# A change to a kernel

A Trainium2 kernel in raw Bass. Each change is traced through the code before it is run; then its result is given, and at the end why.

## The inputs

The reference program's inputs, by name, type and shape:

~~~text
x: float32 [4, 256, 256]
ctx_2048: float32 [4, 256, 256]
itok_BxS_0_1023: int32 [4, 256]
g_xattn: float32 [1]
g_ffn: float32 [1]
L0_xattn_W_kvc: float32 [256, 64]
L0_xattn_W_dq: float32 [256, 96]
L0_xattn_W_uq: float32 [96, 2048]
L0_xattn_W_qr: float32 [96, 1024]
L0_xattn_W_uk: float32 [64, 2048]
L0_xattn_W_kr: float32 [64, 64]
L0_xattn_W_uv: float32 [64, 2048]
L0_xattn_W_o: float32 [2048, 256]
L0_ffn_w1: float32 [1024, 256]
L0_ffn_b1: float32 [1024]
L0_ffn_ln_g: float32 [1024]
L0_ffn_ln_b: float32 [1024]
L0_ffn_w2: float32 [256, 1024]
L0_ffn_b2: float32 [256]
~~~

## The kernel

This version passes the check below. Parts that the changes do not touch are left out, as marked.

~~~python
from contextlib import ExitStack
import numpy as np
import concourse.bass as bass
from concourse import mybir
B, S, D = 4, 256, 256
H, HD, R = 16, 128, 64
KVC, QC = 64, 96
INNER = 1024
LOOKBACK = 8
P = 128
TILES = S // P
DC = D // P
IC = INNER // P
PAIRS = H // 2
GROUP = 4
STEPS = H // GROUP
F = B * TILES
N = F * STEPS
AHEAD = 2
SCALE = float(1.0 / np.sqrt(np.float32(HD + R)))
NEG = -1e30
# ... lines 22 to 24 left out
EYE, IOTA, COS, SIN, CONSTS = 0, P, P + S, P + 3 * S, P + 4 * S
def shape_constants():
    half = R // 2
    freq = (np.float32(1.0) / np.float32(10000.0) ** (np.arange(half, dtype=np.float32) / np.float32(half)))
    ang = np.arange(S, dtype=np.float32)[None, :] * freq.astype(np.float32)[:, None]
    cos, sin = np.cos(ang).astype(np.float32), np.sin(ang).astype(np.float32)
    one = np.ones((KVC, S), np.float32)
    c = np.zeros((P, CONSTS), np.float32)
    c[:, EYE:EYE + P] = np.eye(P, dtype=np.float32)
    c[:, IOTA:IOTA + S] = np.arange(S, dtype=np.float32)[None, :] + LOOKBACK / 2
    c[:, COS:COS + S] = np.concatenate([one, cos, cos])
    c[:, COS + S:COS + 2 * S] = np.concatenate([cos, cos, one])
    c[:, SIN:SIN + S] = np.concatenate([-sin, sin, -sin, sin])
    return c
def build(nc, x, ctx_kv, itok, g_xattn, g_ffn, W_kvc, W_dq, W_uq, W_qr, W_uk, W_kr, W_uv, W_o,
          w1, b1, ln_g, ln_b, w2, b2, consts, out):
    fp32, bf16, i32 = mybir.dt.float32, mybir.dt.bfloat16, mybir.dt.int32
    ALU, ACT, AX = mybir.AluOpType, mybir.ActivationFunctionType, mybir.AxisListType
    KT = S // P
    with ExitStack() as stack:
        def sb(name, shape, dt=fp32):
            return stack.enter_context(nc.sbuf_tensor(name, shape, dt))
        def ps(name, shape, dt=fp32):
            return stack.enter_context(nc.psum_tensor(name, shape, dt))
        def sem(name):
            return stack.enter_context(nc.semaphore(name))
        x_all = sb("x_all", [P, F, D])
        ctx_all = sb("ctx_all", [P, F, D])
# ... lines 53 to 62 stand in the diff
        w2_sb = sb("w2_sb", [P, DC, INNER])
        b1_bc = sb("b1_bc", [P, INNER])
        g_bc = sb("g_bc", [P, INNER])
        lb_bc = sb("lb_bc", [P, INNER])
        b2_bc = sb("b2_bc", [P, D])
        gates = sb("gates", [P, 2])
        wuk = wuk_wuv[0:KVC, :, :]
        wuqT = sb("wuqT", [HD, 2, 4, QC])
        wukT = sb("wukT", [HD, 2, 4, KVC])
# ... lines 72 to 79 stand in the diff
        w1q = sb("w1q", [P, IC * D], bf16)
        w2q = sb("w2q", [P, DC * INNER], bf16)
        eye_b = sb("eye_b", [P, P], bf16)
        ones = sb("ones", [P, P])
        half_neg = sb("half_neg", [P, F])
        eps = sb("eps", [P, F])
        inv_inner = sb("inv_inner", [P, 1])
# ... lines 87 to 103 stand in the diff
        a_mv = sb("a_mv", [P, F, 2])
# ... lines 105 to 111 stand in the diff
        turned = sb("turned", [P, 2, S])
        prob = prob_room[:, :].rearrange("p (n h s) -> p n h s", n=2, h=GROUP)
        probT = probT_room[:, :].rearrange("p (n t h s) -> p n t h s", n=2, t=KT, h=GROUP)
        neg_max = sb("neg_max", [P, 2, GROUP])
        rsum = sb("rsum", [P, 2, GROUP])
        lat = sb("lat", [P, 2, GROUP, KVC])
        latT = sb("latT", [P, PAIRS, P])
# ... lines 119 to 122 left out
        xqT = sb("xqT", [P, DC, P], bf16)
# ... lines 124 to 136 left out
            return x_small[:, i:i + 1]
        def hs(i):
            return h_small[:, i:i + 1]
        bank_pair = ps("bank_pair", [P, 512])
        bank_swap = ps("bank_swap", [P, 512])
        bank_score = ps("bank_score", [P, 2, 512])
        bank_prob = ps("bank_prob", [P, 512])
# ... lines 144 to 150 stand in the diff
        mask_made = sem("mask_made")
        far_ready = sem("far_ready")
        far_turned = sem("far_turned")
# ... lines 154 to 159 stand in the diff
        xn_ready = sem("xn_ready")
        xT_ready = sem("xT_ready")
        xT_copied = sem("xT_copied")
        cT_ready = sem("cT_ready")
        cT_copied = sem("cT_copied")
        qc_ready = sem("qc_ready")
        qc_copied = sem("qc_copied")
        kvc_ready = sem("kvc_ready")
        kvc_copied = sem("kvc_copied")
        kvk_ready = sem("kvk_ready")
        kvk_copied = sem("kvk_copied")
# ... lines 171 to 183 left out
        pair_ready = sem("pair_ready")
        pair_turned = sem("pair_turned")
        pair_half = sem("pair_half")
        pair_done = sem("pair_done")
# ... lines 188 to 221 left out
        eye = cst[:, EYE:EYE + P]
        iota = cst[:, IOTA:IOTA + S]
        cos_tab = cst[:, COS:COS + 2 * S].rearrange("p (e s) -> p e s", e=2)
        sin_tab = cst[:, SIN:SIN + S]
# ... lines 226 to 233 left out
        def choose(eng, main):
# ... lines 235 to 238 left out
            with eng.Else():
                main(KT)
        LEAD = 3
        def run_tiles(eng, body, before=lambda f: None):
# ... lines 243 to 246 left out
            with eng.Fori(LEAD, F - 1) as f:
                before(f)
                body(f)
            for f in range(F - 1, F + LEAD):
                before(f)
                body(f)
        def there(f, lag):
            return not known(f) or 0 <= f - lag < F
# ... lines 255 to 260 stand in the diff
            def load(dst, src, name):
                sp.dma_start(dst, src).then_inc(in_sems[name], 16)
            x_v = x.rearrange("b (t p) d -> p (b t) d", p=P)
# ... lines 264 to 274 stand in the diff
            out_v = out.rearrange("b (t p) d -> (b t) p d", p=P)
            with sp.Fori(0, F) as f:
                sp.wait_ge(y_done, f + 1)
                sp.dma_start(out_v[bass.ds(f, 1), :, :].rearrange("o p d -> p (o d)"), y[:, :]).then_inc(out_stored, 16)
            sp.wait_ge(out_stored, 16 * F)
# ... lines 280 to 315 stand in the diff
            for k in range(AHEAD):
                add_rope_step(0, k)
            links = {"base": 0, "n": 0}
            def link(ins):
                links["n"] += 1
                ins.then_inc(pool_link, 1)
                pool.wait_ge(pool_link, links["base"] + links["n"])
            def small(dst, a, b, op):
                return nc.gpsimd.tensor_tensor(dst, a, b, op)
            pow_half, eps1 = half_neg[:, 0:1], eps[:, 0:1]
            def feed_forward(f, k):
                if k == 1 and there(f, 3):
                    pool.wait_ge(h_sumsq, f - 2)
                    link(small(hs(MS), hs(SQ), inv_inner[:, :], ALU.mult))
                    link(small(hs(MS), hs(MS), eps1, ALU.add))
                    small(hs(RRMS), hs(MS), pow_half, ALU.pow).then_inc(h_rrms, 1)
                if k == 2 and there(f, 1):
                    pool.wait_ge(x_moments, f)
                    link(small(xs(VAR), x_mv[:, 1:2], eps1, ALU.add))
                    small(xs(RSTD), xs(VAR), pow_half, ALU.pow).then_inc(x_rstd, 1)
                    pool.wait_ge(x_rstd, f)
                    link(small(xs(SQ), xs(RSTD), xs(RSTD), ALU.mult))
                    link(small(xs(MS), xs(SQ), x_mv[:, 1:2], ALU.mult))
                    link(small(xs(MS), xs(MS), eps1, ALU.add))
                    small(xs(RRMS), xs(MS), pow_half, ALU.pow).then_inc(x_rrms, 1)
                if k == 3 and there(f, 2):
                    pool.wait_ge(h_moments, f - 1)
                    link(small(hs(VAR), h_mv[:, 1:2], eps1, ALU.add))
                    small(hs(RSTD), hs(VAR), pow_half, ALU.pow).then_inc(h_rstd, 1)
            LINKS = 7
            def before(f):
# ... lines 347 to 349 left out
                if known(f):
                    if f == F - 1:
                        links["base"], links["n"] = links["start"] + (F - 1 - LEAD) * LINKS, 0
# ... lines 353 to 357 left out
                        add_rope_step(*ahead(f, k))
                    feed_forward(f, k)
                assert known(f) or links["n"] == LINKS, links["n"]
            run_tiles(pool, body, before)
        @block.scalar
        def _(act):
            def load(dst, src, name):
# ... lines 365 to 397 stand in the diff
                    act.wait_ge(fold_ready, i - 1)
# ... lines 399 to 404 stand in the diff
                    nc.scalar.copy(wuvT[:, 8 * k:8 * k + 8, :],
                                   bank_ff[:, k, :].rearrange("p (h c) -> p h c", h=8)).then_inc(wuvT_copied, 1)
                if known(f) and f == 1:
                    act.wait_ge(wqT_ready, k + 1)
                    src = bank_ff[:, 1, :].bitcast(bf16)
                    dst = w1T[:, k, :] if k < 2 else w2T[:, 4 * (k - 2):4 * (k - 1), :]
                    if k >= 2:
                        src = src.rearrange("p (c n) -> p c n", c=4)
                    nc.scalar.copy(dst, src).then_inc(wqT_copied, 1)
            def feed_forward_start(f, k):
                if k == 0 and there(f, 2):
                    act.wait_ge(xqT_ready, f - 1)
                    nc.scalar.activation(xqT[:, :, :], bank_ff[:, 1, 0:D].rearrange("p (c s) -> p c s", c=DC),
                                         ACT.Copy, bias=-MAGIC).then_inc(xqT_copied, 1)
                if k == 3 and there(f, 3):
                    copy_h(f, 1)
            def copy_h(f, r):
                act.wait_ge(hqT_ready, 2 * (f - 3) + r + 1)
                nc.scalar.activation(hqT[:, 4 * r:4 * r + 4, :], bank_ff[:, 1 - r, :].rearrange("p (c s) -> p c s", c=4),
                                     ACT.Copy, bias=-MAGIC).then_inc(hqT_copied, 1)
# ... lines 425 to 432 left out
            def sum_squares(f):
                act.wait_ge(h_ready, f - 2)
                nc.scalar.activation(junk[:, :], h[:, :], ACT.Square, accum_out=hs(SQ)).then_inc(h_sumsq, 1)
            def copy_latT(f, k):
# ... lines 437 to 440 left out
                nc.scalar.copy(latT[:, 2 * k:2 * k + 2, :],
                               bank_lat[:, 0:2 * P].rearrange("p (j s) -> p j s", j=2)).then_inc(latT_copied, 1)
            def copy_probT(f, k, kts):
# ... lines 444 to 446 left out
                for kt in range(kts):
                    act.wait_ge(probT_ready, n * kts + kt + 1)
                    nc.scalar.copy(probT[:, k % 2, kt, :, :],
                                   bank_prob[:, :].rearrange("p (h s) -> p h s", h=GROUP)).then_inc(probT_copied, 1)
            def exponentials(f, k, kts):
# ... lines 452 to 456 left out
                for j in range(GROUP):
                    last = nc.scalar.activation(prob[:, k % 2, j, 0:kts * P], src[:, j, :], ACT.Exp,
                                                bias=neg_max[:, k % 2, j:j + 1])
                last.then_inc(exp_done, 1)
            def main(kts):
                def body(f):
                    for k in range(STEPS):
# ... lines 464 to 470 left out
                        if not known(f) or f < F:
                            exponentials(f, k, kts)
                        prepare(f, k)
                        feed_forward_end(f, k)
                run_tiles(act, body)
            choose(act, main)
# ... lines 477 to 533 stand in the diff
                for j in range(4):
                    nc.tensor.transpose(bank_score[:, 0, j * QC:(j + 1) * QC], wuq[:, 4 * i + j, :], eye[0:QC, 0:QC])
                    last = nc.tensor.transpose(bank_score[:, 1, j * KVC:(j + 1) * KVC], wuk[:, 4 * i + j, :], eye[0:KVC, 0:KVC])
                last.then_inc(wt_ready, 1)
            transpose_weights(0)
            for i in range(H // 4):
                if i + 1 < H // 4:
                    transpose_weights(i + 1)
                pe.wait_ge(wt_copied, i + 1)
                if i:
                    pe.wait_ge(fold_copied, i)
                for j in range(4):
                    last = nc.tensor.matmul(bank_prob[0:QC, j * KVC:(j + 1) * KVC], wuqT[:, i % 2, j, :], wukT[:, i % 2, j, :],
# ... lines 547 to 553 stand in the diff
                pe.wait_ge(pair_turned, s)
                src = qcT[:, bass.ds(f * P, P)]
                for j in range(2):
                    for e in range(2):
                        nc.tensor.matmul(bank_pair[:, (2 * j + e) * P:(2 * j + e + 1) * P], wcat[:, 2 * k + j, e, :], src,
                                         start=True, stop=True)
                for j in range(2):
                    last = nc.tensor.matmul(bank_swap[:, j * P:(j + 1) * P], wswap[:, 2 * k + j, :], src, start=True, stop=True)
                last.then_inc(pair_ready, 1)
            pe.wait_ge(wcopies, 1)
            pe.wait_ge(fold_copied, H // 4)
            for k in range(AHEAD):
                project(0, k)
            def prepare_mid(f, k):
                if known(f) and f == 0 and k == 0:
                    pe.wait_ge(in_sems["wuv"], 16)
                    pe.wait_ge(wide_ready, 1)
                    for i in range(H // 8):
                        for j in range(8):
                            last = nc.tensor.transpose(bank_ff[:, i, j * KVC:(j + 1) * KVC], wuk_wuv[KVC:P, 8 * i + j, :],
                                                       eye[KVC:P, KVC:P])
                        last.then_inc(wuvT_ready, 1)
            def prepare_end(f, k):
                if known(f) and f == 0:
                    if k == 1:
                        pe.wait_ge(in_sems["wo"], 16)
                        pe.wait_ge(wuvT_copied, 2)
                    if k in (1, 2):
                        for i in (2 * k - 2, 2 * k - 1):
                            if i >= 2:
                                pe.wait_ge(m_copied, i - 1)
                            for j in range(4):
                                hh = 4 * i + j
                                last = nc.tensor.matmul(bank_ff[(j % 2) * KVC:(j % 2 + 1) * KVC, i % 2, (j // 2) * D:(j // 2 + 1) * D],
                                                        wuvT[:, hh, :], wo[:, hh, :], start=True, stop=True)
                            last.then_inc(m_ready, 1)
                    if k == 3:
                        pe.wait_ge(wabs_ready, 1)
                        pe.wait_ge(m_copied, H // 4)
                        nc.tensor.matmul(bank_ff[:, 1, 0:2], ones[:, :], wabs[:, :], start=True, stop=True).then_inc(wtot_ready, 1)
            def transpose_ternary(f, k):
                if known(f) and f == 1:
# ... lines 596 to 598 left out
                    dst = bank_ff[:, 1, :].bitcast(bf16)
                    for j in range(8):
# ... lines 601 to 605 left out
                        last = nc.tensor.transpose(dst[:, j * P:(j + 1) * P], src, eye_b[:, :])
                    last.then_inc(wqT_ready, 1)
            def scores(f, k, kts):
# ... lines 609 to 612 left out
                pe.wait_ge(pair_done, B + n + 1)
                per = GROUP // kts
                b = f // TILES
                for i in range(kts):
                    bank = bank_score[:, k % 2 if kts == 1 else i, :]
                    nc.tensor.matmul(bank.rearrange("p (h s) -> p h s", h=per), eye_b[:, :],
                                     mask[:, bass.ds(f, 1), 0:kts * P].broadcast_to([P, per, kts * P]),
                                     start=True, stop=False, skip_group_check=True)
                    for j in range(per):
                        hh = per * i + j
                        last = nc.tensor.matmul(bank[:, j * kts * P:(j + 1) * kts * P],
                                                qcat[:, k, hh // 2, hh % 2, :], kcat[:, b, hh % 2, 0:kts * P],
                                                start=False, stop=(j == per - 1), skip_group_check=True)
                last.then_inc(score_ready, 1)
            def transpose_probs(f, k, kts):
                n = step_no(f, k)
                pe.wait_ge(exp_done, n + 1)
                for kt in range(kts):
                    if not (known(n) and n * kts + kt == 0):
                        pe.wait_ge(probT_copied, n * kts + kt)
                    for j in range(GROUP):
                        last = nc.tensor.transpose(bank_prob[:, j * P:(j + 1) * P], prob[:, k % 2, j, kt * P:(kt + 1) * P], eye)
                    last.then_inc(probT_ready, 1)
            def values(f, k, kts):
                n = step_no(f, k)
                b = f // TILES
# ... lines 639 to 641 left out
                for j in range(GROUP):
                    for kt in range(kts):
                        last = nc.tensor.matmul(bank_lat[:, j * (KVC + 1):(j + 1) * (KVC + 1)], probT[:, k % 2, kt, j, :],
                                                kvc1[:, b * KT + kt, :], start=(kt == 0), stop=(kt == kts - 1))
                last.then_inc(lat_ready, 1)
            def transpose_lat(f, k):
                pe.wait_ge(lat_done, step_no(f, k) + 1)
                for j in range(2):
                    last = nc.tensor.transpose(bank_lat[:, j * P:(j + 1) * P],
                                               lat[:, k % 2, 2 * j:2 * j + 2, :].rearrange("p h c -> p (h c)"), eye)
                last.then_inc(latT_ready, 1)
            def attn_out(c):
                pe.wait_ge(latT_copied, (c + 1) * STEPS)
                if known(c) and c == 0:
                    pe.wait_ge(m_copied, H // 4)
                else:
                    pe.wait_ge(z_done, c)
                for j in range(PAIRS):
                    last = nc.tensor.matmul(bank_ff[:, 0, 0:D], latT[:, j, :], m_sb[:, j, :],
                                            start=(j == 0), stop=(j == PAIRS - 1))
                last.then_inc(attn_ready, 1)
            def transpose_x(c):
# ... lines 664 to 666 left out
                for j in range(DC):
                    last = nc.tensor.transpose(bank_ff[:, 1, j * P:(j + 1) * P], xl[:, j * P:(j + 1) * P], eye)
                last.then_inc(xqT_ready, 1)
            def up(c):
# ... lines 671 to 673 left out
                for half in range(2):
                    for j in range(DC):
                        last = nc.tensor.matmul(bank_ff[:, half, :], xqT[:, j, :], w1T[:, j, half * 512:(half + 1) * 512],
                                                start=(j == 0), stop=(j == DC - 1))
                last.then_inc(up_ready, 1)
            def transpose_h(c, r, f):
                if r:
                    if there(f, 1):
                        pe.wait_ge(x1_done, f)
                    else:
                        pe.wait_ge(z_done, c + 1 if c + 1 == F else c + 2)
                else:
                    pe.wait_ge(hq_ready, c + 1)
                    pe.wait_ge(z_done, F if known(c) and c + 2 > F else c + 2)
                for j in range(4):
                    last = nc.tensor.transpose(bank_ff[:, 1 - r, j * P:(j + 1) * P], h[:, (4 * r + j) * P:(4 * r + j + 1) * P], eye)
                last.then_inc(hqT_ready, 1)
            def down(c):
                pe.wait_ge(hqT_copied, 2 * c + 2)
                for j in range(IC):
                    last = nc.tensor.matmul(bank_ff[:, 0, 0:D], hqT[:, j, :], w2T[:, j, :], start=(j == 0), stop=(j == IC - 1))
# ... lines 695 to 709 left out
            def main(kts):
                def body(f):
                    for k in range(STEPS):
# ... lines 713 to 715 left out
                        if not known(f) or f < F:
# ... lines 717 to 736 left out
        def _(dve):
            links = {"base": 0, "n": 0}
            def link(ins):
                links["n"] += 1
                ins.then_inc(dve_link, 1)
                dve.wait_ge(dve_link, links["base"] + links["n"])
# ... lines 743 to 746 left out
            nc.vector.memset(kvc1[:, :, KVC:KVC + 1], 1.0)
            dve.wait_ge(in_sems["eye"], 16)
            nc.vector.tensor_copy(eye_b[:, :], eye).then_inc(consts_made, 1)
            def input_moments(i, lo, hi):
                dve.wait_ge(in_sems["x0" if lo == 0 else "x1"], 16)
                for f in range(lo, hi):
                    last = nc.vector.bn_stats(a_stats[:, f, :], x_all[:, f, :])
                link(last)
                for f in range(lo, hi):
                    last = nc.vector.bn_aggr(a_mv[:, f, :], a_stats[:, f, :])
                link(last)
                nc.vector.tensor_scalar(a_var[:, lo:hi], a_mv[:, lo:hi, 1], EPS, None, ALU.add).then_inc(a_var_ready, 1)
            def input_norm(i, lo, hi):
                dve.wait_ge(a_root_ready, i + 1)
                for f in range(lo, hi):
# ... lines 762 to 805 stand in the diff
                nc.vector.tensor_copy(wcat[:, 2 * i:2 * i + 2, 0, 0:KVC], src[:, :, 0, :])
                nc.vector.tensor_copy(wcat[:, 2 * i:2 * i + 2, 1, R:P], src[:, :, 1, :]).then_inc(fold_copied, 1)
            dve.wait_ge(far_turned, 1)
            link(nc.vector.tensor_reduce(farthest[0:1, 1:2], bank_ff[0:1, 0, 0:P], AX.X, ALU.max))
            nc.vector.tensor_scalar(wide[:, :], farthest[0:1, 1:2], mid * mid, None, ALU.is_gt).then_inc(wide_ready, 1)
            def turn_step(f, k):
                s = B + step_no(f, k)
                at = (f % TILES) * P
                cos = cos_tab[:, :, bass.ds(at, P)].unsqueeze(1).broadcast_to([P, 2, 2, P])
                sin = sin_tab[:, bass.ds(at, P)].unsqueeze(1).broadcast_to([P, 2, P])
                dve.wait_ge(pair_ready, s + 1)
                if not (known(f) and f == 0):
                    dve.wait_ge(score_ready, step_no(f, k) - STEPS + 1)
                nc.vector.tensor_tensor(qcat[:, k, :, :, :], bank_pair[:, :].rearrange("p (j e s) -> p j e s", j=2, e=2),
                                        cos, ALU.mult)
                dve.wait_ge(pair_done, B if known(f) and step_no(f, k) < 2 else s - 1)
                nc.vector.tensor_tensor(turned[:, k % 2, :].rearrange("p (j s) -> p j s", j=2),
                                        bank_swap[:, 0:S].rearrange("p (j s) -> p j s", j=2), sin, ALU.mult).then_inc(pair_turned, 1)
            for k in range(AHEAD):
                turn_step(0, k)
            def prepare(f, k):
                if not known(f):
                    return
                if f == 0 and k == 0:
                    dve.wait_ge(in_sems["w1"], 16)
                    nc.vector.tensor_reduce(wabs[:, 0:1], w1_sb[:, :, :], AX.XY, ALU.add, apply_absolute_value=True)
                if f == 0 and k in (1, 2):
                    for i in (2 * k - 2, 2 * k - 1):
                        dve.wait_ge(m_ready, i + 1)
                        nc.vector.tensor_copy(m_sb[:, 2 * i:2 * i + 2, :],
                                              bank_ff[:, i % 2, :].rearrange("p (j n) -> p j n", j=2)).then_inc(m_copied, 1)
                if f == 0 and k == 2:
                    dve.wait_ge(in_sems["w2"], 16)
                    nc.vector.tensor_reduce(wabs[:, 1:2], w2_sb[:, :, :], AX.XY, ALU.add,
                                            apply_absolute_value=True).then_inc(wabs_ready, 1)
                if f == 0 and k == 3:
                    dve.wait_ge(wtot_ready, 1)
                    link(nc.vector.tensor_scalar(wmean[:, :], bank_ff[:, 1, 0:2], 1.0 / (INNER * D), 1e-5, ALU.mult, ALU.max))
                    link(nc.vector.reciprocal(winv[:, :], wmean[:, :]))
                    ternary(0, w1_sb[:, :, :].rearrange("p c n -> p (c n)"), w1q)
                if f == 1 and k == 0:
                    ternary(1, w2_sb[:, :, :].rearrange("p c n -> p (c n)"), w2q)
            def ternary(i, src, dst):
                link(nc.vector.tensor_scalar(src, src, winv[:, i:i + 1], 1.0, ALU.mult, ALU.min))
                link(nc.vector.tensor_scalar(src, src, -1.0, MAGIC, ALU.max, ALU.add))
                nc.vector.tensor_scalar(dst[:, :], src, MAGIC, None, ALU.subtract).then_inc(wq_ready, 1)
            def quantise(src, small, layer, root, count, deq, ready):
# ... lines 853 to 856 left out
                link(nc.vector.tensor_scalar(small(YMAX), small(AMAX), small(RRMS), 1e-5, ALU.mult, ALU.max))
                nc.vector.tensor_scalar(deq, small(YMAX), 1.0 / QMAX, wmean[:, layer:layer + 1], ALU.mult, ALU.mult)
                link(nc.vector.reciprocal(small(YINV), small(YMAX)))
                link(nc.vector.tensor_scalar(small(QMUL), small(YINV), QMAX, small(RRMS), ALU.mult, ALU.mult))
                nc.vector.tensor_scalar(src, src, small(QMUL), MAGIC, ALU.mult, ALU.add).then_inc(ready, 1)
            def take_wait():
                nc.vector.memset(pad[:, :], 0.0)
            def layer_norm_h(f):
                if True:
                    dve.wait_ge(h_rstd, f - 2)
                    link(nc.vector.scalar_tensor_tensor(h[:, :], z[:, :], h_mv[:, 0:1], g_bc[:, :], ALU.subtract, ALU.mult))
                    nc.vector.scalar_tensor_tensor(h[:, :], h[:, :], hs(RSTD), lb_bc[:, :], ALU.mult, ALU.add).then_inc(h_ready, 1)
                pass
            def feed_forward_first(f, k):
                if k == 1 and there(f, 2):
                    dve.wait_ge(up_ready, f - 1)
                    for half in range(2):
                        last = nc.vector.scalar_tensor_tensor(z[:, half * 512:(half + 1) * 512], bank_ff[:, half, :],
                                                              x_deq[:, 0:1], b1_bc[:, half * 512:(half + 1) * 512],
                                                              ALU.mult, ALU.add)
                    last.then_inc(z_done, 1)
            def feed_forward(f, k):
# ... lines 879 to 883 left out
                if k == 2 and there(f, 1):
                    x1 = x_all[:, f - 1, :]
                    dve.wait_ge(attn_ready, f)
                    nc.vector.scalar_tensor_tensor(x1, bank_ff[:, 0, 0:D], tgate[:, 0:1], x1, ALU.mult, ALU.add).then_inc(x1_done, 1)
                    dve.wait_ge(x1_done, f)
                    take_wait()
                    link(nc.vector.bn_stats(x_stats[:, :], x1))
# ... lines 891 to 893 left out
                    link(nc.vector.tensor_scalar(xl[:, :], x1, x_mv[:, 0:1], xs(RSTD), ALU.subtract, ALU.mult))
                    quantise(xl[:, :], xs, 0, x_rrms, f, x_deq[:, 0:1], xq_ready)
                if k == 3 and there(f, 2):
# ... lines 897 to 899 left out
                    link(last)
                    take_wait()
                    nc.vector.bn_aggr(h_mv[:, :], h_stats[:, :]).then_inc(h_moments, 1)
                if k == 3 and there(f, 3):
                    dve.wait_ge(down_ready, f - 2)
                    link(nc.vector.scalar_tensor_tensor(ytmp[:, :], bank_ff[:, 0, 0:D], h_deq[:, 0:1], b2_bc[:, :],
                                                        ALU.mult, ALU.add))
                    if not (known(f) and f == 3):
                        dve.wait_ge(out_stored, 16 * (f - 3))
                    nc.vector.scalar_tensor_tensor(y[:, :], ytmp[:, :], tgate[:, 1:2], x_all[:, f - 3, :],
                                                   ALU.mult, ALU.add).then_inc(y_done, 1)
# ... lines 911 to 917 left out
            def normalise(f, k):
                n = step_no(f, k)
                dve.wait_ge(lat_ready, n + 1)
                src = bank_lat[:, 0:GROUP * (KVC + 1)].rearrange("p (h c) -> p h c", h=GROUP)
                nc.vector.reciprocal(rsum[:, k % 2, :], src[:, :, KVC]).then_inc(rsum_done, 1)
# ... lines 923 to 925 left out
                nc.vector.tensor_tensor(lat[:, k % 2, :, :], src[:, :, 0:KVC],
                                        rsum[:, k % 2, :].unsqueeze(2).broadcast_to([P, GROUP, KVC]),
                                        ALU.mult).then_inc(lat_done, 1)
            dve.wait_ge(gates_done, 1)
            for name in ("b1", "b2", "g", "lb"):
                dve.wait_ge(in_sems[name], 16)
            LINKS = 13
            so_far = links["n"]
            def main(kts):
                links["base"], links["n"] = so_far, 0
                def before(f):
# ... lines 937 to 940 left out
                    elif f == F - 1:
                        links["base"], links["n"] = links["start"] + (F - 1 - LEAD) * LINKS, 0
                def body(f):
                    for k in range(STEPS):
                        n = step_no(f, k)
                        feed_forward_first(f, k)
                        if not known(f) or f < F:
# ... lines 948 to 957 left out
_INS = ['x', 'ctx_2048', 'itok_BxS_0_1023', 'g_xattn', 'g_ffn', 'L0_xattn_W_kvc', 'L0_xattn_W_dq',
# ... lines 959 to 978 left out
~~~

## The check

Each version is built for the chip and then run in the instruction-level simulator with its race detector on. The run must end, and the outputs must be finite and agree with the reference within bounds. A version can fail by a data race, a semaphore race, a deadlock, NaN or inf, wrong values, a read of memory that it has not written, or a refusal by the build. The simulator fills memory that was never written with NaN and refuses most reads of bytes that still belong to an earlier tile.

## Change 1, to the kernel above

~~~diff
--- before.py
+++ after.py
@@ -53,10 +53,9 @@
         seg_i = sb("seg_i", [P, F], i32)
         cst = sb("cst", [P, CONSTS])
         wdq = sb("wdq", [P, DC, QC])
-        wkvc = sb("wkvc", [P, DC, KVC])
-        wkr = sb("wkr", [KVC, R])
+        wkvc = sb("wkvc", [P, DC, 2, KVC])
+        wkr = sb("wkr", [KVC, 2, R])
         wuq = sb("wuq", [QC, H, HD])
-        wqr = sb("wqr", [QC, H, R])
         wuk_wuv = sb("wuk_wuv", [P, H, HD])
         wo = sb("wo", [HD, H, D])
         w1_sb = sb("w1_sb", [P, IC, D])
@@ -72,8 +71,7 @@
         wuvT = sb("wuvT", [HD, H, KVC])
         wcat = sb("wcat", [QC, PAIRS, 2, P])
         wswap = sb("wswap", [QC, PAIRS, P])
-        kcat_w = sb("kcat_w", [KVC, 2, P])
-        kswap_w = sb("kswap_w", [KVC, P])
+        wkr_swap = sb("wkr_swap", [KVC, 2, R])
         m_sb = sb("m_sb", [P, PAIRS, D])
         w1T = sb("w1T", [P, DC, INNER], bf16)
         w2T = sb("w2T", [P, IC, D], bf16)
@@ -87,17 +85,16 @@
         pad = sb("pad", [P, 1])
         mask = sb("mask", [P, F, S], bf16)
         seg_f = sb("seg_f", [P, F])
+        neg_seg = sb("neg_seg", [P, F])
         far = sb("far", [P, F])
         farthest = sb("farthest", [P, 2])
         wide = sb("wide", [1, 1], i32)
-        dist = sb("dist", [P, 2, S])
         tgate = sb("tgate", [P, 2])
         wabs = sb("wabs", [P, 2])
         wmean = sb("wmean", [P, 2])
         winv = sb("winv", [P, 2])
         prob_room = sb("prob_room", [P, 2 * GROUP * KT * P])
-        xnT = prob_room[:, 0:DC * S].rearrange("p (c s) -> p c s", c=DC)
-        ctxT = prob_room[:, DC * S:2 * DC * S].rearrange("p (c s) -> p c s", c=DC)
+        xnT, ctxT = (prob_room[:, o:o + 2 * DC * S].rearrange("p (n c s) -> p n c s", n=2, c=DC) for o in (0, 2 * DC * S))
         probT_room = sb("probT_room", [P, 2 * KT * GROUP * P])
         xn = probT_room[:, :].rearrange("p (f n) -> p f n", f=F)
         a_stats = sb("a_stats", [P, F, 6])
@@ -105,7 +102,6 @@
         a_var = sb("a_var", [P, F])
         a_root = sb("a_root", [P, F])
         qcT = sb("qcT", [QC, B * S])
-        kvcT = sb("kvcT", [KVC, S])
         kcat = sb("kcat", [P, B, 2, S])
         kvc1 = sb("kvc1", [P, B * KT, KVC + 1])
         qcat = sb("qcat", [P, STEPS, 2, 2, P])
@@ -144,7 +140,7 @@
         bank_lat = ps("bank_lat", [P, 512])
         bank_ff = ps("bank_ff", [P, 2, 512])
         in_sems = {n: sem("in_" + n) for n in (
-            "x0", "x1", "ctx0", "ctx1", "seg", "eye", "rope", "wdq", "wkvc", "wkr", "wuq", "wqr", "wuk", "wuv",
+            "x0", "x1", "ctx0", "ctx1", "seg", "eye", "rope", "wdq", "wkvc", "wkr", "wuq", "wqr0", "wqr1", "wuk", "wuv",
             "wo", "w1", "w2", "b1", "g", "lb", "b2", "gate0", "gate1")}
         out_stored = sem("out_stored")
         consts_made = sem("consts_made")
@@ -154,6 +150,8 @@
         wide_ready = sem("wide_ready")
         kweights = sem("kweights")
         wcopies = sem("wcopies")
+        seg_ready = sem("seg_ready")
+        dist_ready = sem("dist_ready")
         gates_done = sem("gates_done")
         a_var_ready = sem("a_var_ready")
         a_root_ready = sem("a_root_ready")
@@ -255,6 +253,10 @@
         def score_banks(k, kts):
             banks = bank_score[:, k % 2, :] if kts == 1 else bank_score[:, :, :].rearrange("p i s -> p (i s)")
             return banks.rearrange("p (h s) -> p h s", h=GROUP)
+        def input_banks(b):
+            return bank_score if b % 2 == 0 else bank_ff
+        def square_dist(i):
+            return (z if i < F // 2 else h)[:, i % (F // 2) * S:(i % (F // 2) + 1) * S]
         block = stack.enter_context(nc.Block())
         @block.sync
         def _(sp):
@@ -264,11 +266,20 @@
             load(cst[:, 0:COS], consts[:, 0:COS], "eye")
             load(x_all[:, 0:TILES, :], x_v[:, 0:TILES, :], "x0")
             load(wdq[:, :, :], W_dq.rearrange("(c p) n -> p c n", p=P), "wdq")
+            load(cst[:, COS:CONSTS], consts[:, COS:CONSTS], "rope")
             load(x_all[:, TILES:F, :], x_v[:, TILES:F, :], "x1")
+            wqr_pair = W_qr.rearrange("k (j e n) -> k j e n", e=2, n=R)
+            load(wcat[:, :, 0, KVC:P], wqr_pair[:, :, 0, :], "wqr0")
+            load(wcat[:, :, 1, 0:R], wqr_pair[:, :, 1, :], "wqr1")
             load(wuq[:, :, :], W_uq.rearrange("k (h n) -> k h n", h=H), "wuq")
             load(wuk, W_uk.rearrange("k (h n) -> k h n", h=H), "wuk")
+            load(wuk_wuv[KVC:P, :, :], W_uv.rearrange("k (h n) -> k h n", h=H), "wuv")
             load(wo[:, :, :], W_o.rearrange("(h p) n -> p h n", p=P), "wo")
+            load(gates[:, 0:1], g_xattn.partition_broadcast(P), "gate0")
+            load(gates[:, 1:2], g_ffn.partition_broadcast(P), "gate1")
+            load(w1_sb[:, :, :], w1.rearrange("(c p) n -> p c n", p=P), "w1")
             load(w2_sb[:, :, :], w2.rearrange("(c p) n -> p c n", p=P), "w2")
+            load(b1_bc[:, :], b1.partition_broadcast(P), "b1")
             load(g_bc[:, :], ln_g.partition_broadcast(P), "g")
             load(lb_bc[:, :], ln_b.partition_broadcast(P), "lb")
             load(b2_bc[:, :], b2.partition_broadcast(P), "b2")
@@ -280,36 +291,29 @@
         @block.gpsimd
         def _(pool):
             half = R // 2
-            pool.wait_ge(in_sems["eye"], 16)
-            pool.wait_ge(in_sems["wkr"], 16)
-            nc.gpsimd.tensor_copy(kcat_w[:, 0, 0:KVC], eye[0:KVC, 0:KVC])
-            nc.gpsimd.tensor_copy(kcat_w[:, 0, KVC:P], wkr[:, :])
-            nc.gpsimd.tensor_copy(kcat_w[:, 1, 0:R], wkr[:, :])
-            nc.gpsimd.tensor_copy(kcat_w[:, 1, R:P], eye[0:KVC, 0:KVC])
-            for o in (0, R):
-                nc.gpsimd.tensor_copy(kswap_w[:, o:o + half], wkr[:, half:R])
-                last = nc.gpsimd.tensor_copy(kswap_w[:, o + half:o + R], wkr[:, 0:half])
-            last.then_inc(kweights, 1)
             pool.wait_ge(consts_made, 1)
-            for i, (lo, hi) in enumerate(((0, TILES), (TILES, F))):
+            def input_root(i, lo, hi):
                 pool.wait_ge(a_var_ready, i + 1)
                 nc.gpsimd.tensor_tensor(a_root[:, lo:hi], a_var[:, lo:hi], half_neg[:, lo:hi], ALU.pow).then_inc(a_root_ready, 1)
-            pool.wait_ge(in_sems["wqr"], 16)
-            wqr_pair = wqr[:, :, :].rearrange("k (j e) n -> k j e n", e=2)
-            nc.gpsimd.tensor_copy(wcat[:, :, 0, KVC:P], wqr_pair[:, :, 0, :])
-            nc.gpsimd.tensor_copy(wcat[:, :, 1, 0:R], wqr_pair[:, :, 1, :])
-            for o, e in ((0, 1), (R, 0)):
-                nc.gpsimd.tensor_copy(wswap[:, :, o:o + half], wqr_pair[:, :, e, half:R])
-                last = nc.gpsimd.tensor_copy(wswap[:, :, o + half:o + R], wqr_pair[:, :, e, 0:half])
-            last.then_inc(wcopies, 1)
+            input_root(0, 0, TILES)
+            pool.wait_ge(in_sems["wkvc"], 16)
+            nc.gpsimd.tensor_copy(wkvc[:, :, 1, :], wkvc[:, :, 0, :]).then_inc(kweights, 1)
+            pool.wait_ge(in_sems["wkr"], 16)
+            for e in range(2):
+                nc.gpsimd.tensor_copy(wkr_swap[:, e, 0:half], wkr[:, 0, half:R])
+                nc.gpsimd.tensor_copy(wkr_swap[:, e, half:R], wkr[:, 0, 0:half])
+            nc.gpsimd.tensor_copy(wkr[:, 1, :], wkr[:, 0, :]).then_inc(kweights, 1)
+            input_root(1, TILES, F)
             def add_rope(even, odd, add_even, add_odd, s):
                 pool.wait_ge(pair_turned, s + 1)
                 nc.gpsimd.tensor_tensor(odd, odd, add_odd, ALU.add).then_inc(pair_half, 1)
                 pool.wait_ge(pair_half, s + 1)
                 nc.gpsimd.tensor_tensor(even, even, add_even, ALU.add).then_inc(pair_done, 1)
                 pool.wait_ge(pair_done, s + 1)
-            with pool.Fori(0, B) as b:
-                add_rope(kcat[KVC:P, b, 0, :], kcat[0:R, b, 1, :], turned[KVC:P, 0, :], turned[0:R, 0, :], b)
+            with pool.Fori(0, B // 2) as i:
+                for e in range(2):
+                    b = 2 * i + e
+                    add_rope(kcat[KVC:P, b, 0, :], kcat[0:R, b, 1, :], turned[KVC:P, e, :], turned[0:R, e, :], b)
             def add_rope_step(f, k):
                 t = turned[:, k % 2, :].rearrange("p (j s) -> p j s", j=2)
                 add_rope(qcat[KVC:P, k, :, 0, :], qcat[0:R, k, :, 1, :], t[KVC:P, :, :], t[0:R, :, :], B + step_no(f, k))
@@ -365,33 +369,46 @@
                 act.dma_start(dst, src).then_inc(in_sems[name], 16)
             ctx_v = ctx_kv.rearrange("b (t p) d -> p (b t) d", p=P)
             load(ctx_all[:, 0:TILES, :], ctx_v[:, 0:TILES, :], "ctx0")
-            load(wkvc[:, :, :], W_kvc.rearrange("(c p) n -> p c n", p=P), "wkvc")
-            load(wkr[:, :], W_kr, "wkr")
+            load(wkvc[:, :, 0, :], W_kvc.rearrange("(c p) n -> p c n", p=P), "wkvc")
+            load(wkr[:, 0, :], W_kr, "wkr")
             load(ctx_all[:, TILES:F, :], ctx_v[:, TILES:F, :], "ctx1")
-            load(cst[:, COS:CONSTS], consts[:, COS:CONSTS], "rope")
             with nc.allow_non_contiguous_dma(reason="1024 token numbers"):
                 load(seg_i[:, :], itok.rearrange("b (t p) -> p (b t)", p=P), "seg")
-            load(wqr[:, :, :], W_qr.rearrange("k (h n) -> k h n", h=H), "wqr")
-            load(gates[:, 0:1], g_xattn.partition_broadcast(P), "gate0")
-            load(gates[:, 1:2], g_ffn.partition_broadcast(P), "gate1")
-            load(wuk_wuv[KVC:P, :, :], W_uv.rearrange("k (h n) -> k h n", h=H), "wuv")
-            load(w1_sb[:, :, :], w1.rearrange("(c p) n -> p c n", p=P), "w1")
-            load(b1_bc[:, :], b1.partition_broadcast(P), "b1")
-            act.wait_ge(consts_made, 1)
-            for b in range(B):
+            def copy_x(b):
                 act.wait_ge(xT_ready, b + 1)
-                nc.scalar.copy(xnT, bank_score[:, 0, :].rearrange("p (c s) -> p c s", c=DC)).then_inc(xT_copied, 1)
+                if b >= 2:
+                    act.wait_ge(qc_ready, b - 1)
+                nc.scalar.copy(xnT[:, b % 2, :, :], input_banks(b)[:, 0, :].rearrange("p (c s) -> p c s", c=DC)).then_inc(xT_copied, 1)
+            def copy_latents(b):
                 act.wait_ge(kvc_ready, b + 1)
-                nc.scalar.copy(kvcT[:, :], bank_lat[0:KVC, 0:S]).then_inc(kvc_copied, 1)
+                nc.scalar.copy(kcat[0:KVC, b, 0, :], bank_lat[0:KVC, 0:S])
+                nc.scalar.copy(kcat[KVC:P, b, 1, :], bank_lat[KVC:P, 0:S]).then_inc(kvc_copied, 1)
                 act.wait_ge(qc_ready, b + 1)
                 nc.scalar.activation(qcT[:, b * S:(b + 1) * S], bank_prob[0:QC, 0:S], ACT.Copy,
                                      scale=SCALE).then_inc(qc_copied, 1)
+            def copy_keys(b):
                 act.wait_ge(kvk_ready, b + 1)
                 nc.scalar.copy(kvc1[:, b * KT:(b + 1) * KT, 0:KVC],
-                               bank_ff[:, 0, 0:KT * KVC].rearrange("p (t c) -> p t c", t=KT)).then_inc(kvk_copied, 1)
-            act.wait_ge(in_sems["gate0"], 16)
-            act.wait_ge(in_sems["gate1"], 16)
-            nc.scalar.activation(tgate[:, :], gates[:, :], ACT.Tanh).then_inc(gates_done, 1)
+                               bank_prob[:, S:S + KT * KVC].rearrange("p (t c) -> p t c", t=KT)).then_inc(kvk_copied, 1)
+            act.wait_ge(consts_made, 1)
+            copy_x(0)
+            copy_latents(0)
+            for b in range(1, B):
+                copy_x(b)
+                copy_keys(b - 1)
+                if b == 1:
+                    act.wait_ge(seg_ready, 1)
+                    for i in range(F):
+                        last = nc.scalar.activation(square_dist(i), iota, ACT.Square, bias=neg_seg[:, i:i + 1])
+                    last.then_inc(dist_ready, 1)
+                copy_latents(b)
+            copy_keys(B - 1)
+            half = R // 2
+            for e, o in ((1, 0), (0, KVC)):
+                act.wait_ge(in_sems[f"wqr{e}"], 16)
+                nc.scalar.copy(wswap[:, :, o:o + half], wcat[:, :, e, o + half:o + R])
+                last = nc.scalar.copy(wswap[:, :, o + half:o + R], wcat[:, :, e, o:o + half])
+            last.then_inc(wcopies, 1)
             for i in range(H // 4):
                 act.wait_ge(wt_ready, i + 1)
                 if i >= 2:
@@ -399,6 +416,9 @@
                 nc.scalar.copy(wuqT[:, i % 2, :, :], bank_score[:, 0, 0:4 * QC].rearrange("p (h c) -> p h c", h=4))
                 nc.scalar.copy(wukT[:, i % 2, :, :],
                                bank_score[:, 1, 0:4 * KVC].rearrange("p (h c) -> p h c", h=4)).then_inc(wt_copied, 1)
+            act.wait_ge(in_sems["gate0"], 16)
+            act.wait_ge(in_sems["gate1"], 16)
+            nc.scalar.activation(tgate[:, :], gates[:, :], ACT.Tanh).then_inc(gates_done, 1)
             def prepare(f, k):
                 if known(f) and f == 0 and k < 2:
                     act.wait_ge(wuvT_ready, k + 1)
@@ -477,57 +497,66 @@
         @block.tensor
         def _(pe):
             pe.wait_ge(in_sems["eye"], 16)
-            for b in range(B):
+            def transpose_inputs(b):
+                banks = input_banks(b)
                 pe.wait_ge(in_sems["ctx0" if b == 0 else "ctx1"], 16)
-                if b:
-                    pe.wait_ge(cT_copied, b)
+                if b >= 2:
+                    pe.wait_ge(cT_copied, b - 1)
                 for t in range(TILES):
                     for c in range(DC):
-                        last = nc.tensor.transpose(bank_score[:, 1, c * S + t * P:c * S + (t + 1) * P],
+                        last = nc.tensor.transpose(banks[:, 1, c * S + t * P:c * S + (t + 1) * P],
                                                    ctx_all[:, b * TILES + t, c * P:(c + 1) * P], eye)
                 last.then_inc(cT_ready, 1)
                 pe.wait_ge(xn_ready, 1 if b == 0 else 2)
-                if b:
-                    pe.wait_ge(xT_copied, b)
+                if b >= 2:
+                    pe.wait_ge(xT_copied, b - 1)
                 for t in range(TILES):
                     for c in range(DC):
-                        last = nc.tensor.transpose(bank_score[:, 0, c * S + t * P:c * S + (t + 1) * P],
+                        last = nc.tensor.transpose(banks[:, 0, c * S + t * P:c * S + (t + 1) * P],
                                                    xn[:, b * TILES + t, c * P:(c + 1) * P], eye)
                 last.then_inc(xT_ready, 1)
-                if b == 0:
-                    pe.wait_ge(in_sems["wkvc"], 16)
-                    pe.wait_ge(in_sems["wdq"], 16)
+            def latents(b):
                 pe.wait_ge(cT_copied, b + 1)
                 if b:
                     pe.wait_ge(kvc_copied, b)
+                else:
+                    pe.wait_ge(kweights, 1)
+                    pe.wait_ge(in_sems["wdq"], 16)
                 for c in range(DC):
-                    last = nc.tensor.matmul(bank_lat[0:KVC, 0:S], wkvc[:, c, :], ctxT[:, c, :], start=(c == 0), stop=(c == DC - 1))
+                    last = nc.tensor.matmul(bank_lat[:, 0:S], wkvc[:, c, :, :].rearrange("p e n -> p (e n)"), ctxT[:, b % 2, c, :],
+                                            start=(c == 0), stop=(c == DC - 1))
                 last.then_inc(kvc_ready, 1)
                 pe.wait_ge(xT_copied, b + 1)
                 if b:
-                    pe.wait_ge(qc_copied, b)
+                    pe.wait_ge(kvk_copied, b)
                 for c in range(DC):
-                    last = nc.tensor.matmul(bank_prob[0:QC, 0:S], wdq[:, c, :], xnT[:, c, :], start=(c == 0), stop=(c == DC - 1))
+                    last = nc.tensor.matmul(bank_prob[0:QC, 0:S], wdq[:, c, :], xnT[:, b % 2, c, :], start=(c == 0), stop=(c == DC - 1))
                 last.then_inc(qc_ready, 1)
+            def keys(b):
                 pe.wait_ge(kvc_copied, b + 1)
                 if b:
                     pe.wait_ge(pair_turned, b)
                 else:
-                    pe.wait_ge(kweights, 1)
-                for e in range(2):
-                    nc.tensor.matmul(bank_pair[:, e * S:(e + 1) * S], kcat_w[:, e, :], kvcT[:, :], start=True, stop=True)
-                nc.tensor.matmul(bank_swap[:, 0:S], kswap_w[:, :], kvcT[:, :], start=True, stop=True).then_inc(pair_ready, 1)
-                if b:
-                    pe.wait_ge(kvk_copied, b)
+                    pe.wait_ge(kweights, 2)
+                kvcT = kcat[0:KVC, b, 0, :]
+                nc.tensor.matmul(bank_pair[:, 0:S], wkr[:, :, :].rearrange("k e n -> k (e n)"), kvcT, start=True, stop=True)
+                nc.tensor.matmul(bank_swap[:, 0:S], wkr_swap[:, :, :].rearrange("k e n -> k (e n)"), kvcT,
+                                 start=True, stop=True).then_inc(pair_ready, 1)
+                pe.wait_ge(qc_copied, b + 1)
                 for kt in range(KT):
-                    last = nc.tensor.transpose(bank_ff[:, 0, kt * KVC:(kt + 1) * KVC], kvcT[:, kt * P:(kt + 1) * P],
+                    last = nc.tensor.transpose(bank_prob[:, S + kt * KVC:S + (kt + 1) * KVC], kcat[0:KVC, b, 0, kt * P:(kt + 1) * P],
                                                eye[0:KVC, 0:KVC])
                 last.then_inc(kvk_ready, 1)
+            transpose_inputs(0)
+            latents(0)
+            for b in range(1, B):
+                transpose_inputs(b)
+                keys(b - 1)
+                latents(b)
+            keys(B - 1)
             pe.wait_ge(in_sems["wuq"], 16)
             pe.wait_ge(in_sems["wuk"], 16)
-            pe.wait_ge(xT_copied, B)
-            pe.wait_ge(cT_copied, B)
-            pe.wait_ge(qc_copied, B)
+            pe.wait_ge(kvk_copied, B)
             def transpose_weights(i):
                 if i:
                     pe.wait_ge(wt_copied, i)
@@ -547,7 +576,6 @@
                                             start=True, stop=True)
                 last.then_inc(fold_ready, 1)
             pe.wait_ge(far_ready, 1)
-            pe.wait_ge(kvk_copied, B)
             nc.tensor.matmul(bank_ff[0:1, 0, 0:P], farthest[:, 0:1], eye, start=True, stop=True).then_inc(far_turned, 1)
             def project(f, k):
                 s = B + step_no(f, k)
@@ -762,44 +790,42 @@
                     last = nc.vector.tensor_scalar(xn[:, f, :], x_all[:, f, :], a_mv[:, f, 0:1], a_root[:, f:f + 1],
                                                    ALU.subtract, ALU.mult)
                 last.then_inc(xn_ready, 1)
-            def turn(dst, cos, swapped, sin, slot, s):
-                dve.wait_ge(pair_ready, s + 1)
-                nc.vector.tensor_tensor(dst, bank_pair[:, :], cos, ALU.mult)
-                nc.vector.tensor_tensor(turned[:, slot, :].rearrange("p (j s) -> p j s", j=2) if len(sin.shape) == 3 else turned[:, slot, :],
-                                        swapped, sin, ALU.mult).then_inc(pair_turned, 1)
-            def input_keys(b):
+            def copy_ctx(b):
                 dve.wait_ge(cT_ready, b + 1)
-                if b:
-                    dve.wait_ge(kvc_ready, b)
-                nc.vector.tensor_copy(ctxT, bank_score[:, 1, :].rearrange("p (c s) -> p c s", c=DC)).then_inc(cT_copied, 1)
+                if b >= 2:
+                    dve.wait_ge(kvc_ready, b - 1)
+                nc.vector.tensor_copy(ctxT[:, b % 2, :, :],
+                                      input_banks(b)[:, 1, :].rearrange("p (c s) -> p c s", c=DC)).then_inc(cT_copied, 1)
             def turn_keys(b):
                 dve.wait_ge(pair_ready, b + 1)
-                nc.vector.tensor_tensor(kcat[:, b, :, :], bank_pair[:, :].rearrange("p (e s) -> p e s", e=2), cos_tab, ALU.mult)
-                if b:
-                    dve.wait_ge(pair_done, b)
-                nc.vector.tensor_tensor(turned[:, 0, :], bank_swap[:, 0:S], sin_tab, ALU.mult).then_inc(pair_turned, 1)
+                nc.vector.tensor_tensor(kcat[KVC:P, b, 0, :], bank_pair[KVC:P, 0:S], cos_tab[KVC:P, 0, :], ALU.mult)
+                nc.vector.tensor_tensor(kcat[0:R, b, 1, :], bank_pair[0:R, 0:S], cos_tab[0:R, 1, :], ALU.mult)
+                if b >= 2:
+                    dve.wait_ge(pair_done, b - 1)
+                nc.vector.tensor_tensor(turned[:, b % 2, :], bank_swap[:, 0:S], sin_tab, ALU.mult).then_inc(pair_turned, 1)
             input_moments(0, 0, TILES)
             input_norm(0, 0, TILES)
-            input_keys(0)
+            copy_ctx(0)
             input_moments(1, TILES, F)
-            dve.wait_ge(in_sems["rope"], 16)
-            turn_keys(0)
-            input_norm(1, TILES, F)
-            for b in range(1, B):
-                input_keys(b)
-                turn_keys(b)
             mid = (P - 1) / 2
             dve.wait_ge(in_sems["seg"], 16)
             link(nc.vector.tensor_copy(seg_f[:, :], seg_i[:, :]))
+            nc.vector.tensor_scalar(neg_seg[:, :], seg_f[:, :], -1.0, None, ALU.mult).then_inc(seg_ready, 1)
             link(nc.vector.tensor_scalar(far[:, :], seg_f[:, :], mid, None, ALU.subtract))
             link(nc.vector.tensor_tensor(far[:, :], far[:, :], far[:, :], ALU.mult))
             nc.vector.tensor_reduce(farthest[:, 0:1], far[:, :], AX.X, ALU.max).then_inc(far_ready, 1)
-            for i in range(F):
-                d = dist[:, i % 2, :]
-                link(nc.vector.tensor_scalar(d, iota, seg_f[:, i:i + 1], None, ALU.subtract))
-                link(nc.vector.tensor_tensor(d, d, d, ALU.mult))
-                last = nc.vector.tensor_scalar(mask[:, i, :], d, (LOOKBACK / 2) ** 2, NEG, ALU.is_gt, ALU.mult)
+            input_norm(1, TILES, F)
+            dve.wait_ge(in_sems["rope"], 16)
+            for b in range(1, B):
+                copy_ctx(b)
+                turn_keys(b - 1)
+            dve.wait_ge(dist_ready, 1)
+            for i, room in enumerate((z, h)):
+                last = nc.vector.tensor_scalar(mask[:, i * F // 2:(i + 1) * F // 2, :],
+                                               room[:, :].rearrange("p (f s) -> p f s", s=S),
+                                               (LOOKBACK / 2) ** 2, NEG, ALU.is_gt, ALU.mult)
             last.then_inc(mask_made, 1)
+            turn_keys(B - 1)
             for i in range(H // 4):
                 dve.wait_ge(fold_ready, i + 1)
                 src = bank_prob[0:QC, 0:4 * KVC].rearrange("k (j e c) -> k j e c", e=2, c=KVC)
~~~

### Trace

1. Hunks in order.
- SBUF: `wkvc` [P,DC,2,KVC], `wkr` [KVC,2,R], new `wkr_swap`, `neg_seg`; `wqr`, `kcat_w`, `kswap_w`, `dist`, `kvcT` go; `xnT`, `ctxT` get two slots in `prob_room`.
- Semaphores: `wqr0`, `wqr1`, `seg_ready`, `dist_ready`.
- Helpers: `input_banks` (`bank_score` for even b, `bank_ff` for odd), `square_dist` (in `z`, `h`).
- Sync: loads rope, `W_qr` straight into `wcat`, wuv, gates, w1, b1.
- Pool: `kweights` counts to 2; key rope uses `turned[:, e]`.
- Scalar: `copy_x`, `copy_latents`, `copy_keys`, squares, `wswap` copies, tanh moved later.
- Tensor: `transpose_inputs`, `latents`, `keys`; final waits become `kvk_copied >= B`; the wait before the far matmul goes.
- Vector: `copy_ctx`, split `turn_keys`, `neg_seg`, mask from `z` and `h`.

2. Shapes. `prob_room` has 2·4·2·128 = 2048 columns; `2*DC*S` = 1024 at offsets 0 and 1024 fits. SBUF shrinks overall. `square_dist` reaches column (3+1)·256 = 1024. The shapes of `z` and `h` are left out; `z[:, half*512:(half+1)*512]` and `h` against `g_bc` (fp32, INNER wide) point to 1024 columns. The `bank_prob` keys occupy 256..384 of 512.

3. Do the `wcat` DMAs land where the copies did? `"k (j e n)"` gives j = 8, head 2j+e, as before. The fold writes `wcat[..,0,0:KVC]` and `[..,1,R:P]`, disjoint. `wswap`: e=1, o=0 reads `wcat[:,:,1,32:64]` and `[0:32]`; e=0, o=64 reads `wcat[:,:,0,96:128]` and `[64:96]`, the old mapping. Each read follows its `wqr{e}` wait, and `project` follows `wcopies >= 1`.

4. Key values. The doubled `wkvc` puts kvc on rows 0:64 and 64:128 of `bank_lat`, copied to `kcat[0:KVC,b,0]` and `kcat[KVC:P,b,1]`, where the old cos table was one. The doubled `wkr` puts the rope key on both halves of `bank_pair[:,0:S]`; `cos_tab[KVC:P,0]` and `cos_tab[0:R,1]` hold cos, cos. `wkr_swap` equals the old `kswap_w`. The four quarters of `kcat[:, b]` are all written. `kvc_copied` sits on the second scalar copy; the PSUM page of the Trainium skill gives ScalarE a strict FIFO queue, and the increment rides an engine instruction.

5. Pool copies. `wkvc[:,:,1]` follows the `wkvc` wait and raises `kweights` to 1; `latents(0)` waits 1. The `wkr_swap` copies and the `wkr[:,1]` copy read only the loaded `wkr[:,0]`, on the same partitions 0:64; `keys(0)` waits 2. `kweights` has one incrementing engine.

6. Deadlock? Orders: PE ti0, lat0, ti1, keys0, lat1, …, ti3, keys2, lat3, keys3. ACT cx0, cl0, cx1, ck0, squares, cl1, …, ck3. DVE norm0, cc0, moments1, seg, norm1, cc1, tk0, cc2, tk1, cc3, tk2, mask, tk3.
- ti1 needs `xn_ready` 2: norm1 needs `a_root_ready` 2, which needs only loads and moments1.
- keys1 needs `pair_turned` 1: tk0 follows cc1 (`cT_ready` 2) and keys0, both earlier on PE.
- lat1 needs `kvk_copied` 1: ck0 follows cx1 (`xT_ready` 2) and keys0.
- keys3 needs tk2, behind cc3 (ti3) and `pair_done` 1. The pool meets that after tk0.
- mask needs `dist_ready`, raised before cl1.
No cycle appears.

7. Input banks. ti2 rewrites `bank_score` after `cT_copied` 1 and `xT_copied` 1; ti3 rewrites `bank_ff` after 2 and 2. ACT reads bank 0 and DVE bank 1, separate banks. cx2 overwrites `xnT` slot 0 after `qc_ready` 1; cc3 overwrites `ctxT` slot 1 after `kvc_ready` 2. Each waits for the slot's last matmul reader.

8. `bank_prob` now holds queries and keys: can two engines meet there? lat(b) writes 0:256 after `kvk_copied` b, which follows ck(b-1), itself after the qc copy of b-1 in ACT order. ACT copies after `qc_ready` b+1. keys(b) transposes after `qc_copied` b+1, and ck(b) reads after `kvk_ready` b+1. The chain is strict for b = 0..3. The `start=True` of lat(b+1) clears bits only after the keys are out. The fold matmuls follow `kvk_copied >= 4`.

9. `bank_lat`: lat(b) waits `kvc_copied` b. `bank_pair`, `bank_swap`: keys(b) waits `pair_turned` b, raised by the third DVE op of tk(b-1), behind both cos reads. `project(0,0)` waits `pair_turned` 4.

10. Removed waits. `xT_copied`, `cT_copied` at B: lat3 already waited both at 4, so `transpose_weights` and the far matmul find their banks empty. `qc_copied` 4 was waited in keys3. `kvk_copied` B only moved earlier. `wkvc` is covered through `kweights` 1. `rope` is still waited before tk0.

11. `turned`. tk2 rewrites slot 0 after `pair_done` 1, tk3 slot 1 after `pair_done` 2; the pool reads slot b%2 after `pair_turned` b+1. `turn_step(0,0)` and `(0,1)` wait `pair_done` 4, after the last key read. The pool counts s = 0..3 as before. Its add touches only the quarters DVE wrote, with both inputs on the same start partition. keys(b) reads `kcat[0:64,b,0]`, a different quarter.

12. `neg_seg` reads `seg_f` after the `link` on the copy. It carries `seg_ready` and adds no link; the removed loop drops 16 links, and `so_far = links["n"]` recounts. The squares read `iota`: ACT waited `consts_made` 1. Lines 743 to 746 are left out; the printed increment follows the `eye` wait, and that DMA covers `cst[:,0:COS]`, `iota` included.

13. Is the mask value kept? (iota − seg)² against 16, with integer operands. A boundary case is distance 4, square exactly 16. The ScalarE page of the Trainium skill lists square at a 1 ULP budget, which does not promise exactness; a value a ULP above 16 would mask the boundary key. This is a possible, unproven, source of wrong values. Mask rows 0:4 come from `z`, 4:8 from `h`, matching `square_dist`.

14. Reuse of `z` and `h`. ACT writes them, DVE reads after `dist_ready`. The next writes are DVE's own at f ≥ 2, behind many DVE waits such as `up_ready`, which descends from scores. The `mask_made` wait on PE is in lines left out. `junk` is a separate name whose declaration is left out.

15. `prob` aliases `xnT`/`ctxT`: the first exp follows scores, which come after lat3 and `pair_done` 5. The moved tanh still precedes `dve.wait_ge(gates_done, 1)` and needs only loads and earlier ACT work; the ACT loop before it needs `fold_ready` from PE, whose fold waits `fold_copied` from DVE code ahead of the gates wait, so nothing circles.

16. Weighing. No certain fault came out. The riskiest new access is the shared `bank_prob`, closed by `pe.wait_ge(qc_copied, b + 1)` and `pe.wait_ge(kvk_copied, b)`. Residual risks are the boundary square and the left-out declarations. The forecast is a pass.

Verdict before the run: it passes the check (chance of passing: 70 in 100).

### Result

The version passed the check.

## Why change 1 passed

A near version failed with a data race:

~~~text
PsumBankConflict: PSUM bank conflict (core 0): Activation READ(bank_lat) and the earlier PE WRITE(bank_lat) both use PSUM bank 5, partitions 0-31, and nothing orders them: the earlier instruction is PE instruction #26 and engine Activation is only synchronized with PE instructions through #24.
Prior Instruction I-1290 :  PE Matmult out=[dt.float32@bank_lat_set:[[512, 128], [1, 256]]] in=[dt.float32@prob_room_set+1792:[[2048, 128], [1, 256]], dt.float32@wkvc_set+128:[[256, 128], [1, 128]]] start_tensor_calc=False stop_tensor_calc=True tile_size=(128, 128) tile_position=(0, 0)  update:S[kvc_ready]++1
[cut]
~~~

From that version to this one:

~~~diff
--- before.py
+++ after.py
@@ -390,5 +390,5 @@
                 act.wait_ge(kvk_ready, b + 1)
                 nc.scalar.copy(kvc1[:, b * KT:(b + 1) * KT, 0:KVC],
-                               bank_lat[:, S:S + KT * KVC].rearrange("p (t c) -> p t c", t=KT)).then_inc(kvk_copied, 1)
+                               bank_prob[:, S:S + KT * KVC].rearrange("p (t c) -> p t c", t=KT)).then_inc(kvk_copied, 1)
             act.wait_ge(consts_made, 1)
             copy_x(0)
@@ -529,5 +529,5 @@
                 pe.wait_ge(xT_copied, b + 1)
                 if b:
-                    pe.wait_ge(qc_copied, b)
+                    pe.wait_ge(kvk_copied, b)
                 for c in range(DC):
                     last = nc.tensor.matmul(bank_prob[0:QC, 0:S], wdq[:, c, :], xnT[:, b % 2, c, :], start=(c == 0), stop=(c == DC - 1))
@@ -543,8 +543,7 @@
                 nc.tensor.matmul(bank_swap[:, 0:S], wkr_swap[:, :, :].rearrange("k e n -> k (e n)"), kvcT,
                                  start=True, stop=True).then_inc(pair_ready, 1)
-                if b:
-                    pe.wait_ge(kvk_copied, b)
+                pe.wait_ge(qc_copied, b + 1)
                 for kt in range(KT):
-                    last = nc.tensor.transpose(bank_lat[:, S + kt * KVC:S + (kt + 1) * KVC], kcat[0:KVC, b, 0, kt * P:(kt + 1) * P],
+                    last = nc.tensor.transpose(bank_prob[:, S + kt * KVC:S + (kt + 1) * KVC], kcat[0:KVC, b, 0, kt * P:(kt + 1) * P],
                                                eye[0:KVC, 0:KVC])
                 last.then_inc(kvk_ready, 1)
@@ -558,5 +557,5 @@
             pe.wait_ge(in_sems["wuq"], 16)
             pe.wait_ge(in_sems["wuk"], 16)
-            pe.wait_ge(qc_copied, B)
+            pe.wait_ge(kvk_copied, B)
             def transpose_weights(i):
                 if i:
@@ -578,5 +577,4 @@
                 last.then_inc(fold_ready, 1)
             pe.wait_ge(far_ready, 1)
-            pe.wait_ge(kvk_copied, B)
             nc.tensor.matmul(bank_ff[0:1, 0, 0:P], farthest[:, 0:1], eye, start=True, stop=True).then_inc(far_turned, 1)
             def project(f, k):
~~~

The deciding rule comes from the Trainium skill, "PSUM — Partial Sum Buffer": two engines on one bank and quadrant collide even at disjoint columns.

The near version put the key transposes in `bank_lat[:, S + kt * KVC:...]`. TensorE runs `keys(0)` and then `latents(1)`, whose matmuls into `bank_lat[:, 0:S]` wait for `cT_copied` 2 and `kvc_copied` 1. ScalarE raises `kvc_copied` 1 before `copy_keys(0)`, so nothing ordered that read against those writes.

The message fits. `prob_room_set+1792` is 1024 + 512 + 256: `ctxT` slot 1, c = 1. The TensorE count is 8 + 4 + 8 + 4 = 24 at the last transpose of `keys(0)`, which raises `kvk_ready` 1. Numbers 25 and 26 are the `kvc_ready` matmuls of `latents(1)`. The reader's instruction line is cut, but the message gives a ScalarE read of `bank_lat` synchronized through number 24. In the near version only `copy_keys(0)` fits: `copy_latents(0)` runs before the wait for `kvk_ready` 1, and `copy_latents(1)` waits for `kvc_ready` 2, which number 26 raises.

Here the keys sit in `bank_prob`, beside the queries, and two waits make the engines alternate. `pe.wait_ge(qc_copied, b + 1)` holds the transposes until the query copy ends. `pe.wait_ge(kvk_copied, b)` holds the next query matmul until the key copy ends. In this phase `copy_latents` is the remaining reader of `bank_lat`, and `kvc_copied` covers it. In the kernel before the change the keys had `bank_ff[:, 0]`, guarded by `kvk_copied`. A chip run of either version: not run.

The trace in hindsight. Step 8 decided it: it followed the shared `bank_prob` through `qc_copied` b + 1 and `kvk_copied` b, the two waits that answer the near version's fault. 

Steps 2, 12 and 14 rested on left-out lines: the shapes of `z` and `h`, the start of the `consts_made` block, the `mask_made` wait and the `junk` declaration. The pass settles those for the check. Step 13's doubt about the square at distance 4 is settled for the simulator; on the chip it is not run.

To carry over. When a software-pipelined reordering puts two results in different columns of one PSUM bank and quadrant, check that every TensorE write there is ordered against the copy-out of both results, one waiting for the other, because disjoint columns in one bank and quadrant do not separate two engines.
